# A change to a kernel

A Trainium2 kernel in raw Bass for eight cores. Each change is traced through the code before it is run; then its result is given, and at the end why.

## The inputs

The reference program's inputs, by name, type and shape, before any split over the cores:

~~~text
x: float32 [32, 100, 512]
ctx_4096: float32 [32, 1444, 512]
L0_attn_attn_qkvw: float32 [512, 1536]
L0_attn_attn_qkvb: float32 [1536]
L0_attn_attn_ow: float32 [512, 512]
L0_attn_attn_ob: float32 [512]
L0_xattn_wq: float32 [512, 512]
L0_xattn_wk: float32 [128, 512]
L0_xattn_wv: float32 [128, 512]
L0_xattn_wo: float32 [512, 512]
L0_xattn_ln_w: float32 [512]
L0_ffn_gate_wq: int32 [1792, 512]
L0_ffn_gate_scale: float32 [1792]
L0_ffn_up_wq: int32 [1792, 512]
L0_ffn_up_scale: float32 [1792]
L0_ffn_down_wq: int32 [512, 1792]
L0_ffn_down_scale: float32 [512]
~~~

## The kernel

This version passes the check below. Parts that the changes do not touch are left out, as marked.

~~~python
from contextlib import ExitStack
import concourse.bass as bass
from concourse import mybir
F32 = mybir.dt.float32
F32R = mybir.dt.float32r
I32 = mybir.dt.int32
ALU = mybir.AluOpType
ACT = mybir.ActivationFunctionType
AX = mybir.AxisListType
CORES, ALL_BATCHES = 8, 32
BATCH, SEQ, HID = ALL_BATCHES // CORES, 100, 512
TOK = BATCH * SEQ
CTX = 1444
HEADS, HD = 32, 16
KV = 8
REP = HEADS // KV
FFN = 1792
EARLY = 12
P = 128
CH = HID // P
EPS = 1e-5
SCALE = 0.25
VW = HD + 1
UN = [484, 480, 480]
UNITS = len(UN)
U0 = [sum(UN[:u]) for u in range(UNITS)]
UT = 4
KTN = [UN[k // UT] // UT for k in range(UNITS * UT)]
KT = len(KTN)
K0 = [sum(KTN[:k]) for k in range(KT)]
KTW, UW = max(KTN), max(UN)
TERMS = 3
STACK = TERMS * HD
PAIRS = 2
HALVES = KV // (2 * PAIRS)
GROUPS = 2 * PAIRS
PARTS = BATCH * HALVES
ROW = 64
COLS = REP * SEQ
GROUP_FULL, GROUP_REST = divmod(COLS, P)
FULL, REST = 2 * GROUP_FULL, 2 * GROUP_REST
PER_PAIR = FULL * UNITS
MAXIMA = PAIRS * (PER_PAIR + 1)
UR = CTX // UNITS + 1
R0 = [0, UR, CTX - UR]
# ... lines 46 to 52 stand in the diff
        nc.tensor.matmul(out, ah, bh, start=first and n == 0, stop=False)
        nc.tensor.matmul(out, ah, bl, start=False, stop=False)
        last = nc.tensor.matmul(out, al, bh, start=False, stop=end and n == len(lhs) - 1)
    return last
def load_key_stacks(queue, keys, kparts, part, loaded):
    for group in range(2):
        for r, kind in enumerate((0, 0, 1)):
# ... lines 60 to 74 stand in the diff
        to = queries[at:at + 2, part * PAIRS:(part + 1) * PAIRS, :].bitcast(F32)
        for a in range(PAIRS):
            first = (group * PAIRS + a) * 2 * GROUP_FULL
            queue.dma_start(to[:, a, 0:GROUP_FULL * P], rows[first:first + 2 * GROUP_FULL, :].bitcast(F32)).then_inc(loaded, 16)
            queue.dma_start(to[:, a, GROUP_FULL * P:COLS], rest[a:a + 1, :, group * GROUP_REST:(group + 1) * GROUP_REST].bitcast(F32)
                            ).then_inc(loaded, 16)
def column(pair, tile):
    group, tile = divmod(tile, GROUP_FULL)
    return (group * PAIRS + pair) * GROUP_FULL + tile
def maximum(n):
    h, i = divmod(n, MAXIMA)
    if i >= PAIRS * PER_PAIR:
        return h, i - PAIRS * PER_PAIR, FULL, 0
    pair, i = divmod(i, PER_PAIR)
    i, group = divmod(i, 2)
    tile, unit = divmod(i, UNITS)
    return h, pair, group * GROUP_FULL + tile, unit
def scores_to_reduce(nc, out, queries, rest_queries, keys, tile, unit):
    if tile < FULL:
        group, tile = divmod(tile, GROUP_FULL)
        rows = slice(ROW * group, ROW * group + STACK)
        return nc.tensor.matmul(out[:, 0:UN[unit]], queries[rows, tile * P:(tile + 1) * P], keys[rows, U0[unit]:U0[unit] + UN[unit]],
                                start=True, stop=True)
    for unit in range(UNITS):
        at = (UNITS - 1 - unit) * REST
        done = nc.tensor.matmul(out[0:UNITS * REST, 0:UR], rest_queries[:, at:at + UNITS * REST], keys[:, R0[unit]:R0[unit] + UR],
# ... lines 101 to 120 left out
def encode_schedule():
# ... lines 122 to 126 left out
    def maxima(count):
        nonlocal reduced
        end = min(reduced + count, MAXIMA)
        steps.extend([("max", n) for n in range(reduced, end)])
        if reduced < end == MAXIMA:
# ... lines 132 to 178 left out
    steps += [("queries", m) for m in range(CH)] + [("weights", 2)]
# ... lines 180 to 223 left out
    assert reduced == MAXIMA
    return steps
def encode(nc, x, xT, ctxT, wqkv, bqk, bv, wout, bout, wqT, lnw, wkvT, head_mask, stage, xT_f, bv_b, bqk_b, mask, prob, xT_h, xT_l, w_h, w_l, xb,
           vaug, kst0, kst1, qst0, qrest0, mrow, mrest, kst1_in, kst1_ones, mrow_in, x1_out, qparts, kparts):
    schedule = encode_schedule()
    ring = Ring([s for s in schedule if s[0] in ("keys", "queries", "values", "turn", "tokens", "tokens_turned", "project",
# ... lines 230 to 237 left out
    with ExitStack() as ctx:
        def sb(name, shape, dt):
            return ctx.enter_context(nc.sbuf_tensor("e_" + name, shape, dt))
        def sem(name):
            return ctx.enter_context(nc.semaphore("e_" + name))
# ... lines 243 to 263 left out
        nsplit = sb("nsplit", [P, 2 * PAIRS, 2, GROUP_FULL], F32R)
        prest = sb("prest", [UNITS * REST, PAIRS], F32)
        nmax = sb("nmax", [P, PAIRS * FULL], F32)
        nrest = sb("nrest", [PAIRS, REST], F32)
# ... lines 268 to 282 left out
        ps_x = ctx.enter_context(nc.psum_tensor("e_ps_x", [P, 2, 512], F32))
# ... lines 284 to 320 left out
        ve_done = sem("ve_done")
        rstd_done = sem("rstd_done")
        x1_done = sem("x1_done")
        x1_sent = [sem(f"x1_sent{i}") for i in range(2)]
        ssq_done = sem("ssq_done")
        me_done = sem("me_done")
        rrms_done = sem("rrms_done")
        hn_done = sem("hn_done")
        hT_high = sem("hT_high")
        q0_high = sem("q0_high")
        q0_sent = sem("q0_sent")
        kst0_ready = sem("kst0_ready")
# ... lines 333 to 338 stand in the diff
        nrest_done = sem("nrest_done")
        mrest_high = sem("mrest_high")
        mrest_done = sem("mrest_done")
        pieces = [wqkv[:, :, HID:2 * HID], wqkv[:, :, 0:HID], wqkv[:, :, 2 * HID:3 * HID], wout, wqT]
        before = [None, None, ("keys", CH - 1), ("queries", CH - 1), ("values", BATCH - 1)]
        first_use = {("keys", 0): 0, ("queries", 0): 1, ("values", 0): 2, ("project", 0): 3, ("early_queries", 0): 4}
        CTX_HALF = 4
        def half_of(piece, h):
            n = 2 * piece + h
            return n if n < CTX_HALF else n + 1
        def tokens4(ps):
            return ps[:, 0:4 * SEQ].rearrange("p (c q) -> p c q", c=4)
        def batch(b):
            return slice(b * SEQ, (b + 1) * SEQ)
        def in_bank(head):
            chunk, rest = divmod(head, 8)
            return (rest // 2) * 4 + chunk * 2 + rest % 2
# ... lines 356 to 363 left out
        def ctx_columns(u):
            return slice(U0[u % UNITS], U0[u % UNITS] + UN[u % UNITS])
        block = ctx.enter_context(nc.Block())
        @block.sync
        def _(sp):
            def load_half(n, src):
                if n >= WS:
                    sp.wait_ge(w_split, n - WS + 1)
                sp.dma_start(stage[:, n % WS, :].rearrange("p (c n) -> p c n", c=src.shape[1]), src).then_inc(w_in[n % WS], 16)
# ... lines 373 to 384 left out
            for h in range(2):
                rows = slice(2 * h, 2 * h + 2)
                sp.dma_start(xT_f[:, rows, :], xT[:, rows, :]).then_inc(xT_in[h], 16)
                load_half(h, pieces[0][:, rows, :])
# ... lines 389 to 404 left out
            for step, *at in schedule:
# ... lines 406 to 423 left out
                        load_x(b + 2)
                elif step == "early_keys":
                    for i in range(2):
                        sp.wait_ge(kp_sent[i], 2 * 16 * ((units_sent + 1 - i) // 2))
                    sp.wait_ge(kst0_ready, 1)
                    load_key_stacks(nc.sync, kst0, kparts[0], 0, kst0_in)
                elif step == "early_queries" and at[0] == CH - 1:
                    for m in range(CH):
                        wait_read(sp, ("early_queries", m))
                    for part, q in enumerate((q0_h, q0_l)):
                        sp.dma_start(qparts[part, 0].rearrange("c p t -> p c t"), q[:, :, :].bitcast(F32)).then_inc(q0_sent, 16)
# ... lines 435 to 441 stand in the diff
                    load_maxima_rows(nc.sync, qst0, 0, mrow, mrest, mrow_in)
                elif step == "second_keys":
                    sp.wait_ge(kst1_ones, 1)
                    load_key_stacks(nc.sync, kst1, kparts[0], 1, kst1_in)
            for i in range(2):
                sp.wait_ge(x1_sent[i], 16 * (BATCH // 2))
                sp.wait_ge(kp_sent[i], 2 * 16 * (CTX_UNITS // 2))
        @block.tensor
        def _(pe):
            def use(step):
                i = ring.bank(step)
# ... lines 453 to 455 left out
            def some_features(out, m, slot, tokens, chunks):
                at = slice(m * P, (m + 1) * P)
                return triple(nc, out, [(w_h[:, slot, c, at], w_l[:, slot, c, at]) for c in chunks],
                              [(xT_h[:, c, tokens], xT_l[:, c, tokens]) for c in chunks], first=0 in chunks, end=CH - 1 in chunks)
            def features(step, slot, tokens=slice(0, TOK), chunks=range(CH)):
                out, full = use(step)
                some_features(out[:, tokens], step[1], slot, tokens, chunks).then_inc(full, 1)
            def half_keys(m):
                assert ring.before(("keys", m)) == 0
                pe.wait_ge(w_split, 1)
                some_features(ps_x[:, ring.bank(("keys", m)), 0:TOK], m, 0, slice(0, TOK), range(CH // 2))
# ... lines 467 to 469 left out
            def turn_rows(step, src):
                out, full = use(step)
                for c in range(CH):
                    done = nc.tensor.transpose(out[:, c * SEQ:(c + 1) * SEQ], src[:, c * P:(c + 1) * P], ident[0:SEQ, 0:SEQ])
                done.then_inc(full, 1)
            def scores(b, n):
                if (b, n) > (0, 0):
                    pe.wait_ge(o_read, 2 * b + n)
                if (b, n) == (0, 0):
                    for m in range(CH):
                        wait_read(pe, ("keys", m))
                        wait_read(pe, ("queries", m))
                for two in range(2):
                    for m in range(2):
                        for r in range(2 * two, 2 * two + 2):
                            rows = slice(32 * r, 32 * r + 32)
                            done = nc.tensor.matmul(ps_s[0:SEQ, r, m * 2 * SEQ:(m + 1) * 2 * SEQ], qT[rows, 2 * n + m, batch(b)],
                                                    kdiag[rows, 2 * n + m, :, batch(b)], start=True, stop=True)
# ... lines 488 to 518 left out
            def ctx_keys(n):
# ... lines 520 to 526 left out
                ctx_share(ps_k, slice(0, P), n)
            def ctx_values(n):
                ctx_share(ps_v, slice(P, 2 * P), n).then_inc(cx_used, 1)
# ... lines 530 to 540 left out
            for s in schedule:
# ... lines 542 to 550 left out
                elif step == "queries":
# ... lines 552 to 565 left out
                elif step == "project":
                    wait_read(pe, ("tokens_turned", at[0]))
                    hidden(s, [(oT_h[:, c, :], oT_l[:, c, :]) for c in range(CH)], 1)
                elif step == "normed_turned":
                    pe.wait_ge(hn_done, at[0] + 1)
                    turn_rows(s, hn)
                elif step == "early_queries":
                    wait_read(pe, ("normed_turned", 0))
                    features(s, 0, batch(0))
                elif step == "max":
                    if at[0] == 0:
# ... lines 577 to 582 stand in the diff
                    pe.wait_ge(nsplit_done, 1)
                    out, full = use(s)
                    nc.tensor.transpose(out[0:2 * PAIRS * FULL, 0:P], nsplit[:, :, :, :].rearrange("p g r t -> p (g r t)").bitcast(F32), ident[:, :])
                    nc.tensor.transpose(out[0:PAIRS, P:P + UNITS * REST], prest[:, :], ident[0:UNITS * REST, 0:UNITS * REST]
                                        ).then_inc(full, 1)
                elif step == "ctx":
                    ctx_keys(*at)
                elif step == "ctx_values":
                    ctx_values(*at)
                elif step == "ctx_turned":
                    turn_values(s)
        @block.scalar
        def _(act):
            def weights(piece, *half):
# ... lines 597 to 599 left out
                for h in half or range(2):
                    n = half_of(piece, h)
                    act.wait_ge(w_in[n % WS], 16 * (n // WS + 1))
                    nc.scalar.copy(w_h[:, slot, 2 * h:2 * h + 2, :], stage[:, n % WS, :].rearrange("p (c n) -> p c n", c=2)).then_inc(w_high, 1)
            def turn(step):
# ... lines 605 to 608 left out
                nc.scalar.copy(pT[:, j % 2], tokens4(ps_x[0:SEQ, ring.bank(step), :])).then_inc(x_read[ring.bank(step)], 1)
            for s in schedule:
# ... lines 611 to 613 left out
                elif step == "inputs":
                    rows = slice(2 * at[0], 2 * at[0] + 2)
                    act.wait_ge(xT_in[at[0]], 16)
                    nc.scalar.copy(xT_h[:, rows, :], xT_f[:, rows, :]).then_inc(in_high, 1)
                elif step == "ctx_weights":
                    act.wait_ge(w_in[CTX_HALF % WS], 16 * (CTX_HALF // WS + 1))
                    nc.scalar.copy(wkv_h[:, :, :], stage[:, CTX_HALF % WS, :].rearrange("p (c n) -> p c n", c=CH)).then_inc(w_high, 1)
                elif step == "split" and not on_pool(at[0]):
# ... lines 622 to 627 left out
                    nc.scalar.copy(cx_h[:, n % CX, 0:w], cx_f[:, n % CF, 0:w]).then_inc(act_high, 1)
                elif step == "ctx_read":
# ... lines 630 to 634 left out
                    nc.scalar.copy(kp_l[:, u % 2, 0:w], ps_k[:, 0:w]).then_inc(k_read, 1)
                    if u > 0:
                        wait_full(act, ("ctx_turned", u - 1))
                    nc.scalar.copy(vT[:, 0:w], ps_v[:, 0:w]).then_inc(vT_done, 1)
                elif step == "ctx_turned":
# ... lines 640 to 643 left out
                    nc.scalar.copy(vaug[0:w, u // UNITS, k:k + UT, :, 0:HD],
                                   ps_x[0:w, ring.bank(s), :].rearrange("p (t g d) -> p t g d", t=UT, g=KV)
                                   ).then_inc(x_read[ring.bank(s)], 1)
                elif step == "exp":
                    b, n, two = at
                    heads = slice(two * HALF_HEADS // 2, (two + 1) * HALF_HEADS // 2)
# ... lines 650 to 653 left out
                elif step == "weigh" and at[2] == QUADS - 1:
# ... lines 655 to 658 left out
                    nc.scalar.copy(oT[:, n, :].rearrange("p (j q) -> p j q", j=QUADS), ps_o).then_inc(o_read, 1)
                elif step == "tokens_turned":
# ... lines 661 to 665 left out
                    nc.scalar.copy(oT_h[:, :, :], tokens4(ps_x[:, ring.bank(s), :])).then_inc(oT_high, 1)
                elif step == "norm":
                    act.wait_ge(x1_done, at[0] + 1)
                    if at[0] > 0:
                        wait_full(act, ("normed_turned", at[0] - 1))
                    nc.scalar.activation(hn[:, :], x1[:, at[0] % 2, :], ACT.Square, scale=HID ** -0.5,
                                         accum_out=ssq[:, :]).then_inc(ssq_done, 1)
                elif step == "normed_turned":
                    wait_full(act, s)
                    nc.scalar.copy(xT_h[:, :, batch(at[0])], tokens4(ps_x[:, ring.bank(s), :])).then_inc(hT_high, 1)
                elif step == "early_queries":
# ... lines 677 to 682 stand in the diff
                slot = piece % 2
                for h in half or range(2):
                    n = half_of(piece, h)
                    dve.wait_ge(w_high, n + 1)
                    nc.vector.tensor_tensor(w_l[:, slot, 2 * h:2 * h + 2, :], stage[:, n % WS, :].rearrange("p (c n) -> p c n", c=2),
                                            w_h[:, slot, 2 * h:2 * h + 2, :].bitcast(F32), ALU.subtract).then_inc(w_split, 1)
            def softmax(b, n):
                for two in range(2):
                    i = 2 * (2 * b + n) + two
                    heads = slice(two * HALF_HEADS // 2, (two + 1) * HALF_HEADS // 2)
                    s = ps_s[0:SEQ, 2 * two:2 * two + 2, 0:4 * SEQ].rearrange("p r (h k) -> p r h k", h=4)
# ... lines 694 to 707 left out
            def tokens(step):
# ... lines 709 to 712 left out
                nc.vector.reciprocal(sums, o[:, :, HD]).then_inc(rsum_done, 1)
# ... lines 714 to 716 left out
                nc.vector.tensor_tensor(otok[:, n * 256:(n + 1) * 256].rearrange("p (h d) -> p h d", d=HD), o[:, :, 0:HD],
                                        sums.unsqueeze(2).to_broadcast([SEQ, HALF_HEADS, HD]), ALU.mult
                                        ).then_inc(x_read[ring.bank(step)], 1)
            for s in schedule:
# ... lines 721 to 723 left out
                elif step == "inputs":
                    rows = slice(2 * at[0], 2 * at[0] + 2)
                    dve.wait_ge(in_high, at[0] + 1)
                    nc.vector.tensor_tensor(xT_l[:, rows, :], xT_f[:, rows, :], xT_h[:, rows, :].bitcast(F32), ALU.subtract).then_inc(in_split, 1)
# ... lines 728 to 740 left out
                elif step == "queries":
# ... lines 742 to 745 left out
                elif step == "values":
# ... lines 747 to 750 left out
                    nc.vector.tensor_tensor(vself[:, at[0], :, 0:HD], ps_x[0:SEQ, ring.bank(s), :].rearrange("p (h d) -> p h d", h=HEADS),
# ... lines 752 to 794 left out
                elif step == "max":
# ... lines 796 to 801 left out
                    else:
                        nc.vector.reduce_max(prest[:, pair:pair + 1], scores[0:UNITS * REST, 0:UR], AX.X).then_inc(x_read[ring.bank(s)], 1)
                    if n == MAXIMA - 1:
# ... lines 805 to 809 left out
                        nc.vector.tensor_copy(nsplit[:, :, 0, :], nmax[:, :].rearrange("p (g t) -> p g t", t=GROUP_FULL)).then_inc(nhigh_done, 1)
                        dve.wait_ge(nhigh_done, 1)
                        nc.vector.tensor_tensor(nsplit[:, :, 1, :], nmax[:, :].rearrange("p (g t) -> p g t", t=GROUP_FULL),
                                                nsplit[:, :, 0, :].bitcast(F32), ALU.subtract).then_inc(nsplit_done, 1)
                elif step == "turn_maxima":
                    turned = ps_x[0:2 * PAIRS * FULL, ring.bank(s), 0:P]
                    rest = ps_x[0:PAIRS, ring.bank(s), P:P + UNITS * REST].rearrange("p (u c) -> p c u", u=UNITS)
                    wait_full(dve, s)
                    nc.vector.tensor_reduce(nrest[:, :], rest, AX.X, ALU.max, negate=True).then_inc(nrest_done, 1)
# ... lines 819 to 824 left out
        def _(pool):
            nc.gpsimd.memset(zeros[:, :], 0.0).then_inc(const_done, 1)
            identity(nc, pool, ident[:, :], zeroed).then_inc(const_done, 1)
            nc.gpsimd.memset(vself[:, :, :, HD:VW], 1.0).then_inc(const_done, 1)
            nc.gpsimd.memset(vaug[:, :, :, :, HD:VW], 1.0).then_inc(const_done, 1)
# ... lines 830 to 832 left out
            for step, *at in schedule:
# ... lines 834 to 849 left out
                    u = at[0]
                    w = UN[u % UNITS]
                    pool.wait_ge(k_read, u + 1)
                    nc.gpsimd.tensor_copy(kp_h[:, u % 2, 0:w], kp_l[:, u % 2, 0:w]).then_inc(kp_high, 1)
                    pool.wait_ge(kp_high, u + 1)
                    nc.gpsimd.tensor_tensor(kp_l[:, u % 2, 0:w], kp_l[:, u % 2, 0:w], kp_h[:, u % 2, 0:w].bitcast(F32),
                                            ALU.subtract).then_inc(kp_low, 1)
                elif step == "early_keys":
                    pool.wait_ge(w_split, 2 * len(pieces) + 1)
                    nc.gpsimd.memset(kst0[:, :, :].bitcast(F32), 1.0).then_inc(kst0_ready, 1)
                    pool.wait_ge(in_split, 2)
                    wait_read(pool, ("queries", CH - 1))
                    wait_read(pool, ("values", BATCH - 1))
                    nc.gpsimd.memset(qrest0[:, :, :].bitcast(F32), 0.0).then_inc(qst0_ready, 1)
                elif step == "second_keys":
                    wait_full(pool, ("turn", BATCH - 1, 1, QUADS - 1))
                    nc.gpsimd.memset(kst1[:, :, :].bitcast(F32), 1.0).then_inc(kst1_ones, 1)
                elif step == "scores" and at[1] == 1:
                    b = at[0]
                    pool.wait_ge(const_in, 3 * 16)
                    pool.wait_ge(xb_in[b % 2], 16 * (b // 2 + 1))
                    nc.gpsimd.tensor_tensor(xb[:, b % 2, :], xb[:, b % 2, :], bout_b[:, :], ALU.add).then_inc(xb_done, 1)
                elif step == "project":
                    b = at[0]
                    pool.wait_ge(mv_done, b + 1)
                    nc.gpsimd.tensor_tensor(ve[:, :], mv[:, 1:2], eps[:, :], ALU.add).then_inc(ve_done, 1)
                    pool.wait_ge(ve_done, b + 1)
                    nc.gpsimd.tensor_tensor(rstd[:, :], ve[:, :], half[:, :], ALU.pow).then_inc(rstd_done, 1)
# ... lines 878 to 883 left out
class FeedMemory:
    STAGES = 4
    HOLD = 4
    def __init__(self, nc, ctx):
        def sb(name, shape, dt):
            return ctx.enter_context(nc.sbuf_tensor("f_" + name, shape, dt))
        TILES = FFN // P
# ... lines 891 to 907 left out
def feed_forward(nc, y, down_h, raw, lows, x2, x2T_h, x2T_l, gate_h, up_h, low_flag, gate_in, gscale, up_in, uscale, down_in, dscale, y_out):
    def build(m, ctx, minus_half, eps):
        def sb(name, shape, dt):
            return ctx.enter_context(nc.sbuf_tensor("f_" + name, shape, dt))
        def sem(name):
            return ctx.enter_context(nc.semaphore("f_" + name))
        TILES = FFN // P
        PIECES = 3
# ... lines 916 to 921 left out
        UNITS = [(tile, 0, BATCH - 1) for tile in range(PRE)] + [(tile, BATCH - 1, BATCH) for tile in range(PRE)]
# ... lines 923 to 941 left out
        raw_in = [[sem(f"raw_in{i}_{k}") for k in range(PIECES)] for i in range(2)]
# ... lines 943 to 986 left out
        def sync(sp, pv_done, steps):
# ... lines 988 to 996 left out
            with sp.Else():
                sp.wait_ge(pv_done, steps)
                for j, (tile, first, end) in enumerate(UNITS):
                    for piece, kind in enumerate(KINDS):
                        if j >= 2:
                            sp.wait_ge(low_done, (j - 2) * PIECES + piece + 1)
                        sp.dma_start(raw[:, j % 2, piece, :], sources[kind][tile]).then_inc(raw_in[j % 2][piece], 16)
                    if first == 0:
# ... lines 1005 to 1008 left out
        def tensor(pe, low, turn_outputs, turn_tokens, project, turn_normed, x2_split):
            def weights(j, piece):
                wait_ready(pe, KINDS[piece], UNITS[j][0])
                if low:
                    pe.wait_ge(low_done, j * PIECES + piece + 1)
                return high(KINDS[piece], UNITS[j][0]), lows[:, j % 2, piece, :]
            def features(ps, j, piece):
                tile, first, end = UNITS[j]
                tokens = slice(first * SEQ, end * SEQ)
                out = ps[:, j % 2, 0:(end - first) * SEQ]
                w_high, w_low = weights(j, piece)
                for c in range(CH):
                    cols = slice(c * P, (c + 1) * P)
# ... lines 1022 to 1032 left out
            def output(j, b):
                tile, first, end = UNITS[j]
                w_high, w_low = high(KINDS[2], tile), lows[:, j % 2, 2, :]
                tokens = slice((b - first) * SEQ, (b - first + 1) * SEQ)
# ... lines 1037 to 1087 left out
        def scalar(act):
            def make_ready(n):
                act.wait_ge(w_in[n % STAGES], 16 * (n // STAGES + 1))
                nc.scalar.copy(high(*WEIGHTS[n]), stage[:, n % STAGES, :]).then_inc(w_high, 1)
            act.wait_ge(scale_in, 32)
            for j, (tile, first, end) in enumerate(UNITS):
# ... lines 1094 to 1096 left out
                columns = slice(0, (end - first) * SEQ)
                nc.scalar.activation(act_g[:, j % 2, columns], ps_g[:, j % 2, columns], ACT.Silu, scale=gs[:, tile:tile + 1]).then_inc(g_act, 1)
                if first == 0:
# ... lines 1100 to 1104 left out
        def vector(dve, low, chain_outputs, chain_tokens, chain_residual, chain_norm, chain_normed):
# ... lines 1106 to 1114 left out
            def hidden(j):
                tile, first, end = UNITS[j]
                columns = slice(0, (end - first) * SEQ)
# ... lines 1118 to 1199 left out
            add(2)
            deviation(3)
            deviation(2)
        return FeedForward(sync, load_first, tensor, scalar, vector, pool, none_low)
    return build
def attend(nc, vaug, kst0, kst1, qst0, qrest0, kst1_in, kst1_ones, first_mrow_in, xT_h, xT_l, wq_h, wq_l, qparts, kparts, x1_in, wo, gate_in, up_in, down_in, size_scratch, x2, x2T_h, x2T_l, gate_h, up_h, low_flag, feed):
    with ExitStack() as ctx:
        def sb(name, shape, dt):
            return ctx.enter_context(nc.sbuf_tensor("c_" + name, shape, dt))
        def sem(name):
            return ctx.enter_context(nc.semaphore("c_" + name))
# ... lines 1211 to 1217 stand in the diff
        PIECES = [("wo", c, None) for c in range(CH)] + [(kind, tile, src) for tile in range(TILES) for kind, src in
                                                          (("gate", gate_in), ("up", up_in), ("down", down_in))]
        STAGES = 3
        LOW_AT, FLAG_AT = 7 * KT + 3, 7 * KT + 8
        def square_at(i):
            return 8 + (i - CH) * 19 // 10
        def to_keep(i):
            kind, at, _ = PIECES[i]
            return kind == "wo" or kind != "down" and at < EARLY
        def kept(i):
            return sum(to_keep(n) for n in range(i + 1))
# ... lines 1229 to 1233 left out
        qst = [qst0] + [sb(f"qst{b}", [P, KV // 2, COLS], F32R) for b in range(1, QB)]
        sb("spare1", [P, KV // 2 * COLS], F32)
        qrest = [qrest0] + [sb(f"qrest{b}", [P, KV // 2, REST_COLS], F32R) for b in range(1, QB)]
        prob = sb("prob", [KTW, 2, GROUPS, REP * SEQ], F32)
        pmax = sb("pmax", [P, 2, PAIRS * FULL, UNITS], F32)
        prest = sb("prest", [UNITS * REST, 2, PAIRS], F32)
        nmax = sb("nmax", [P, PAIRS * FULL], F32)
        nrest = sb("nrest", [PAIRS, REST], F32)
        nsplit = sb("nsplit", [P, 2 * PAIRS, 2, GROUP_FULL], F32R)
        mrow = sb("mrow", [2 * PAIRS * FULL, P], F32R)
        mrest = sb("mrest", [PAIRS, 2, REST], F32R)
        oT = sb("oT", [P, REP * SEQ], F32)
        rsum = sb("rsum", [SEQ, HH], F32)
        otok = sb("otok", [SEQ, HALVES, HID // HALVES], F32)
# ... lines 1248 to 1266 left out
        zeros = qrest0[0:1, :, :].rearrange("p a n -> p (a n)")[:, UNITS * REST:UNITS * REST + P]
        finite = qrest0[0:1, :, :].rearrange("p a n -> p (a n)")[:, 0:COLS]
        ps_st = ctx.enter_context(nc.psum_tensor("c_ps_st", [P, PAIRS, 2, 512], F32))
        ps_mx = ctx.enter_context(nc.psum_tensor("c_ps_mx", [P, MX, 512], F32))
        ps_pv = ctx.enter_context(nc.psum_tensor("c_ps_pv", [P, 512], F32))
        zeroed = sem("zeroed")
        const_done = sem("const_done")
        q_zeroed = [sem(f"q_zeroed{b}") for b in range(QB)]
        k_ones = [None, kst1_ones] + [sem(f"k_ones{i}") for i in range(2, SLOTS)]
        kst_in = [sem("kst_in0"), kst1_in] + [sem(f"kst_in{i}") for i in range(2, SLOTS)]
        f_full = sem("f_full")
# ... lines 1278 to 1283 stand in the diff
        m_full = sem("m_full")
        nhigh_done = sem("nhigh_done")
        nsplit_done = sem("nsplit_done")
        nrest_done = sem("nrest_done")
        mrest_high = sem("mrest_high")
        mrest_done = sem("mrest_done")
        mrow_in = sem("mrow_in")
        st_full = [sem(f"st_full{i}") for i in range(PAIRS)]
        exp_done = [sem(f"exp_done{i}") for i in range(PAIRS)]
        pv_done = sem("pv_done")
        pv_read = sem("pv_read")
        o_full = sem("o_full")
# ... lines 1296 to 1317 left out
        def taken_by(s):
            if s < KT - LEAD:
                return MAXIMA + AHEAD + max(0, -(-(s + 1) * (MAXIMA - AHEAD) // (KT - LEAD)))
            return min(PARTS * MAXIMA, MAXIMA + -(-(s + 1 + LEAD) * MAXIMA // KT))
        def taken(s):
            return range(taken_by(s - 1), taken_by(s))
        def maxima_of(s):
            return next((h for h in range(1, PARTS) if taken_by(s - 2) < MAXIMA * (h + 1) <= taken_by(s - 1)), None)
        def step_work(s):
            h, k = divmod(s, KT)
# ... lines 1328 to 1333 left out
            if h % HALVES == 0 and h > 0 and k in AFTER:
                parts[2] = [(AFTER[k], h // HALVES - 1)] + parts[2]
# ... lines 1336 to 1341 left out
        first = []
        for m in range(CH):
            first += [("features", m)] + [("max", MAXIMA + m * AHEAD // CH + n) for n in range(AHEAD // CH)]
        in_turn = first + [use for s in range(STEPS) for part in step_work(s) for use in part]
# ... lines 1346 to 1349 left out
        def loads(n, slots):
            return n // slots + (n % slots > 0)
        def load_piece(queue, i):
            kind, at, src = PIECES[i]
            if kind == "wo":
                queue.dma_start(stage[:, i % STAGES, :].bitcast(F32), wo[:, at, :]).then_inc(piece_in[i % STAGES], 16)
            else:
                queue.dma_start(stage[:, i % STAGES, :], src[at]).then_inc(piece_in[i % STAGES], 16)
        block = ctx.enter_context(nc.Block())
        @block.sync
        def _(sp):
            def load_keys(h):
                b, part = divmod(h, HALVES)
                if h >= SLOTS:
                    for i in range(PAIRS):
                        sp.wait_ge(st_full[i], KT * (h - SLOTS + 1))
                elif h > 1:
                    sp.wait_ge(k_ones[h], 1)
                load_key_stacks(nc.sync, kst[h % SLOTS], kparts[b], part, kst_in[h % SLOTS])
            def load_queries(b):
                if b == 1:
                    sp.wait_ge(q_sent, 2 * 16 * CH)
                if b < QB:
                    sp.wait_ge(q_zeroed[b], 1)
# ... lines 1374 to 1380 stand in the diff
                sp.wait_ge(mrest_done, h)
                load_maxima_rows(nc.sync, qst[b % QB], part, mrow, mrest, mrow_in)
            def load_x1(b):
                if b > 0:
                    sp.wait_ge(mx_read, place["proj", b - 1] + 1)
                sp.dma_start(x1[:, :], x1_in[b]).then_inc(x1_in_sb, 16)
            def load_pieces(pieces):
                for i in pieces:
                    if i >= STAGES:
                        sp.wait_ge(piece_kept, i - STAGES + 1)
                    load_piece(nc.sync, i)
            def send_queries(m):
                sp.wait_ge(mx_read, place["features", m] + 1)
                for part, q in enumerate((q_h, q_l)):
                    sp.dma_start(qparts[part, 1:, m].rearrange("b p t -> p b t"),
# ... lines 1396 to 1403 left out
            for h in range(PARTS):
                if h > 0 and h + SLOTS - 1 < PARTS:
                    load_keys(h + SLOTS - 1)
                b = h // HALVES + QB - 1
                if h % HALVES == 0 and QB <= b < BATCH:
                    load_queries(b)
                if h % HALVES == 1 and h > 1:
                    load_x1(h // HALVES)
                if h + 1 < PARTS:
                    load_maxima(h + 1)
                if h == LOW_AT // KT:
                    for i in range(PAIRS):
                        sp.wait_ge(st_full[i], KT * (PARTS - 2))
# ... lines 1417 to 1424 left out
        def _(pe):
# ... lines 1426 to 1428 left out
                    pe.wait_ge(mx_read, i)
                elif i >= MX:
                    pe.wait_ge(mx_read, i - MX + 1)
                return bank_of(use)
            def take_maximum(n):
                h, pair, tile, unit = maximum(n)
                b, part = divmod(h, HALVES)
                if n % MAXIMA == 0:
                    if b > 0:
                        pe.wait_ge(qst_in[b % QB], 16 * QST_DMAS * loads(b, QB))
                    pe.wait_ge(kst_in[h % SLOTS], 16 * KST_DMAS * loads(h, SLOTS))
# ... lines 1440 to 1445 stand in the diff
            def features(m):
                bank = to_bank(("features", m))
                at = slice(m * P, (m + 1) * P)
                triple(nc, ps_mx[:, bank, 0:TOK - SEQ], [(wq_h[:, c, at], wq_l[:, c, at]) for c in range(CH)],
                       [(xT_h[:, c, SEQ:TOK], xT_l[:, c, SEQ:TOK]) for c in range(CH)]).then_inc(f_full, 1)
            def turn_maxima(h):
                pe.wait_ge(nsplit_done, h)
                bank = to_bank(("turn", h))
                nc.tensor.transpose(ps_mx[0:2 * PAIRS * FULL, bank, 0:P], nsplit[:, :, :, :].rearrange("p g r t -> p (g r t)").bitcast(F32),
                                    ident[:, :])
                nc.tensor.transpose(ps_mx[0:PAIRS, bank, P:P + UNITS * REST], prest[:, h % 2, :],
                                    ident[0:UNITS * REST, 0:UNITS * REST]).then_inc(m_full, 1)
            def scores(s, pair):
                h, k = divmod(s, KT)
# ... lines 1460 to 1466 left out
                for group in range(2):
                    rows = slice(ROW * group, ROW * group + STACK + 2)
                    done = nc.tensor.matmul(ps_st[0:KTN[k], pair, group, 0:COLS], kst[h % SLOTS][rows, pair, K0[k]:K0[k] + KTN[k]],
                                            qst[h // HALVES % QB][rows, h % HALVES * PAIRS + pair, :], start=True, stop=True)
                done.then_inc(st_full[pair], 1)
            def values(s):
                h, k = divmod(s, KT)
                b, part = divmod(h, HALVES)
# ... lines 1475 to 1478 left out
                for c in range(GROUPS):
                    done = nc.tensor.matmul(ps_pv[32 * c:32 * c + VW, 0:REP * SEQ], vaug[0:KTN[k], b, k, GROUPS * part + c, :],
                                            prob[0:KTN[k], s % 2, c, :], start=k == 0, stop=k == KT - 1)
# ... lines 1482 to 1488 left out
            def turn_rows(step, src, full):
                bank = to_bank(step)
                for c in range(CH):
                    done = nc.tensor.transpose(ps_mx[:, bank, c * SEQ:(c + 1) * SEQ], src[:, c * P:(c + 1) * P], ident[0:SEQ, 0:SEQ])
                done.then_inc(full, 1)
            def turn_tokens(b):
                pe.wait_ge(mx_read, place["out", HALVES * b + HALVES - 1] + 1)
# ... lines 1496 to 1512 left out
            for kind, at in first:
# ... lines 1514 to 1529 left out
                for kind, at in parts[3]:
                    fill[kind](at)
            def x2_split():
                pe.wait_ge(mx_read, place["x2_turned", BATCH - 1] + 1)
            with pe.If(none_low):
                ffn.tensor(pe, False, turn_outputs, turn_tokens, project, turn_normed, x2_split)
            with pe.Else():
                ffn.tensor(pe, True, turn_outputs, turn_tokens, project, turn_normed, x2_split)
        @block.scalar
        def _(act):
            def read_output(h):
                act.wait_ge(pv_done, KT * (h + 1))
# ... lines 1542 to 1547 stand in the diff
                nc.scalar.copy(high, ps_mx[:, bank_of(step), 0:CH * SEQ].rearrange("p (c q) -> p c q", c=CH)).then_inc(high_done, 1)
            def tokens_high(b):
                if b > 0:
                    act.wait_ge(proj_full, b)
                turned_high(("o_turned", b), oT_full, oT_high, oT_h[:, :, :])
            def normed_high(b):
                if b == 0:
                    act.wait_ge(q_sent, 2 * 16 * CH)
                turned_high(("x2_turned", b), x2T_full, x2T_high, x2T_h[:, :, b * SEQ:(b + 1) * SEQ])
            highs = {"o_turned": tokens_high, "x2_turned": normed_high}
            for s in range(STEPS):
                h, k = divmod(s, KT)
                for pair in range(PAIRS):
                    act.wait_ge(st_full[pair], s + 1)
                    if s >= 2:
                        act.wait_ge(pv_done, s - 1)
                    nc.scalar.activation(prob[0:KTN[k], s % 2, 2 * pair:2 * pair + 2, :], ps_st[0:KTN[k], pair, :, 0:REP * SEQ],
# ... lines 1565 to 1570 stand in the diff
                for i in range(CH, len(PIECES)):
                    if square_at(i) + 1 == s and i + STAGES < len(PIECES):
                        act.wait_ge(squared, i - CH + 1)
                        act.wait_ge(piece_kept, kept(i))
                        load_piece(nc.scalar, i + STAGES)
                    if square_at(i) == s:
                        act.wait_ge(piece_in[i % STAGES], 16 * (i // STAGES + 1))
                        if i > CH:
                            act.wait_ge(squared, i - CH)
                        nc.scalar.activation(squares[:, :], stage[:, i % STAGES, :], ACT.Square, accum_out=size[:, i - CH:i - CH + 1]
                                             ).then_inc(squared, 1)
            read_output(PARTS - 1)
            ffn.scalar(act)
        @block.vector
        def _(dve):
            def take_maximum(n):
                h, pair, tile, unit = maximum(n)
                bank = bank_of(("max", n))
                dve.wait_ge(mx_full, n - MAXIMA + 1)
                if n % MAXIMA == 0 and h > 2:
# ... lines 1591 to 1593 left out
                else:
                    out, scores = prest[:, h % 2, pair:pair + 1], ps_mx[0:UNITS * REST, bank, 0:UR]
                nc.vector.reduce_max(out, scores, AX.X).then_inc(mx_read, 1)
                if n % MAXIMA == MAXIMA - 1:
# ... lines 1598 to 1602 left out
                    nc.vector.tensor_copy(nsplit[:, :, 0, :], nmax[:, :].rearrange("p (g t) -> p g t", t=GROUP_FULL)).then_inc(nhigh_done, 1)
                    dve.wait_ge(nhigh_done, h)
                    nc.vector.tensor_tensor(nsplit[:, :, 1, :], nmax[:, :].rearrange("p (g t) -> p g t", t=GROUP_FULL),
# ... lines 1606 to 1613 left out
            def split_maxima(h):
                bank = bank_of(("turn", h))
                turned = ps_mx[0:2 * PAIRS * FULL, bank, 0:P]
                rest = ps_mx[0:PAIRS, bank, P:P + UNITS * REST].rearrange("p (u c) -> p c u", u=UNITS)
# ... lines 1618 to 1620 left out
                nc.vector.tensor_reduce(nrest[:, :], rest, AX.X, ALU.max, negate=True).then_inc(nrest_done, 1)
# ... lines 1622 to 1626 left out
            def outputs(h):
# ... lines 1628 to 1631 left out
                nc.vector.reciprocal(rsum[:, :].rearrange("p (i c) -> p i c", i=REP), o[:, :, :, HD]).then_inc(rsum_done, 1)
                dve.wait_ge(rsum_done, h + 1)
                b, part = divmod(h, HALVES)
                if b > 0:
                    dve.wait_ge(oT_full, b)
                nc.vector.tensor_tensor(otok[:, part].rearrange("p (c i d) -> p i c d", c=GROUPS, i=REP), o[:, :, :, 0:HD],
                                        rsum[:, :].rearrange("p (i c) -> p i c", i=REP).unsqueeze(3).to_broadcast([SEQ, REP, GROUPS, HD]),
# ... lines 1639 to 1651 left out
            def split_normed(b):
                tokens = slice(b * SEQ, (b + 1) * SEQ)
# ... lines 1654 to 1669 left out
            def low_parts(_):
                dve.wait_ge(squared, len(PIECES) - CH)
# ... lines 1672 to 1687 left out
        def _(pool):
# ... lines 1689 to 1695 left out
            for b in range(1, QB):
                nc.gpsimd.memset(qrest[b][:, :, :].bitcast(F32), 0.0).then_inc(q_zeroed[b], 1)
            def keep(i):
                kind, at, _ = PIECES[i]
                pool.wait_ge(piece_in[i % STAGES], 16 * (i // STAGES + 1))
                if kind != "wo":
                    if at == 0:
                        pool.wait_ge(f_full, CH)
                    high = gate_h if kind == "gate" else up_h
                    nc.gpsimd.tensor_copy(high[:, at, :], stage[:, i % STAGES, :]).then_inc(piece_kept, 1)
                    return
                piece = stage[:, i % STAGES, :].bitcast(F32)
                nc.gpsimd.tensor_copy(wo_h[:, at, :], piece).then_inc(wo_high, 1)
                pool.wait_ge(wo_high, at + 1)
                nc.gpsimd.tensor_tensor(wo_l[:, at, :], piece, wo_h[:, at, :].bitcast(F32), ALU.subtract).then_inc(piece_kept, 1)
            def deviation(b):
                pool.wait_ge(mv_done, b + 1)
                nc.gpsimd.tensor_tensor(ve[:, :], mv[:, 1:2], eps[:, :], ALU.add).then_inc(ve_done, 1)
                pool.wait_ge(ve_done, b + 1)
                nc.gpsimd.tensor_tensor(rstd[:, :], ve[:, :], minus_half[:, :], ALU.pow).then_inc(rstd_done, 1)
            def before_piece(b):
                step = (b + 1) * HALVES * KT + next(k for k, kind in AFTER.items() if kind == "proj")
                return next((i for i in range(CH, len(PIECES)) if square_at(i) >= step + 4), len(PIECES))
            for i in range(len(PIECES)):
                for b in range(BATCH):
                    if before_piece(b) == i:
                        deviation(b)
                if to_keep(i):
                    keep(i)
            for b in range(BATCH):
                if before_piece(b) == len(PIECES):
                    deviation(b)
            ffn.pool(pool)
def program(nc, x, xT, ctxT, wqkv, bqk, bv, wout, bout, wqT, lnw, wkvT, head_mask, wo, gate, gscale, up, uscale, down, dscale, y):
    def scratch(name, shape, dt):
        return nc.dram_tensor(name, shape, dt, kind="Internal").ap()
    x1 = scratch("x1_scratch", (BATCH, SEQ, HID), F32)
    qparts = scratch("qparts_scratch", (2, BATCH, CH, P, SEQ), F32)
    kparts = scratch("kparts_scratch", (BATCH, 2, P, CTX), F32)
    low = scratch("low_scratch", (P, 1), F32)
    with ExitStack() as ctx:
# ... lines 1737 to 1741 left out
        vaug = sb("vaug", [KTW, BATCH, KT, KV, VW], F32)
# ... lines 1743 to 1754 left out
        qst0 = sb("qst0", [P, KV // 2, COLS], F32R)
        sb("spare0", [P, KV // 2 * COLS], F32)
        qrest0 = sb("qrest0", [P, KV // 2, REST_COLS], F32R)
# ... lines 1758 to 1761 left out
        mrest = sb("mrest0", [PAIRS, 2, REST], F32R)
# ... lines 1763 to 1774 left out
        with ExitStack() as before:
            early("e_over", [P, 2 * CH * TOK + 4 * CH * HID + 2 * HID - 2 * EARLY * HID])
            encode(nc, x, xT, ctxT, wqkv, bqk, bv, wout, bout, wqT, lnw, wkvT, head_mask, stage, xT_f, bv_b, bqk_b, mask, prob, xT_h, xT_l,
                   w_h, w_l, xb, vaug, kst0, kst1, qst0, qrest0, mrow, mrest, kst1_in, kst1_ones, mrow_in,
                   x1, qparts, kparts)
# ... lines 1780 to 1783 left out
        attend(nc, vaug, kst0, kst1, qst0, qrest0, kst1_in, kst1_ones, mrow_in, xT_h, xT_l, w_h[:, 0], w_l[:, 0], qparts, kparts, x1, wo,
               gate, up, down, low, x2, x2T_h, x2T_l, gate_h, up_h, low_flag,
               feed_forward(nc, y_sb, down_h, raw, lows, x2, x2T_h, x2T_l, gate_h, up_h, low_flag, gate, gscale, up, uscale, down, dscale, y))
def kernel(**inputs):
# ... lines 1788 to 1800 left out
    shared = {
# ... lines 1802 to 1806 left out
        "wqT": by_rows(a["L0_xattn_wq"].reshape(KV, REP, HD, HID).transpose(0, 2, 1, 3).reshape(HID, HID).T),
        "lnw": a["L0_xattn_ln_w"],
        "wkvT": by_rows(np.concatenate([a["L0_xattn_wk"], a["L0_xattn_wv"]], axis=0).T),
        "head_mask": (np.arange(P)[:, None] // HD % 2 == np.arange(2)[None, :]).astype(np.float32),
# ... lines 1811 to 1821 left out
        for core in range(CORES):
# ... lines 1823 to 1828 left out
~~~

## The check

Each version is built for the chip and then run in the instruction-level simulator with its race detector on. The run must end, and the outputs must be finite and agree with the reference within bounds. A version can fail by a data race, a semaphore race, a deadlock, NaN or inf, wrong values, a read of memory that it has not written, or a refusal by the build. The simulator fills memory that was never written with NaN and refuses most reads of bytes that still belong to an earlier tile. The race detector takes semaphore waits and drains, with what follows from them, as order. Queue order serves between TensorE's matmuls and transposes, except in the row-tile case below; on another engine it does not order a compute instruction's write after an earlier compute instruction's read, whatever the distance. It also counts as data races, when nothing orders them, two engines on one PSUM bank and 32-partition quadrant, reads included; two matmuls from different row tiles of one tiling mode into one bank and quadrant; and two Pool instructions in which different Q7 cores both read or both write the same 16 partitions, the cores being counted from each operand's start partition. A wait on an engine's compute instruction covers its earlier compute instructions. Most reads of SBUF or PSUM bytes last written under another tensor's name are refused, padding included.

## Change 1, to the kernel above

~~~diff
--- before.py
+++ after.py
@@ -46,7 +46,7 @@
 REST_COLS = (2 * UNITS - 1) * REST
 MROW_DMAS = 2 * 2 * 2
 KST_DMAS = 2 * TERMS
-QST_DMAS = 2 * 2 * TERMS
+QST_DMAS = 2 * TERMS
 def triple(nc, out, lhs, rhs, first=True, end=True):
     last = None
     for n, ((ah, al), (bh, bl)) in enumerate(zip(lhs, rhs)):
@@ -60,15 +60,18 @@
             at = ROW * group + HD * r
             src = kparts[kind].rearrange("(h a g d) k -> h g d a k", h=HALVES, a=PAIRS, g=2)
             queue.dma_start(keys[at:at + HD].bitcast(F32), src[part, group]).then_inc(loaded, 16)
-def load_query_stacks(queue, queries, rest_queries, qparts, b, loaded):
+def load_query_stacks(queue, queries, qparts, b, loaded):
     for group in range(2):
         for r, kind in enumerate((0, 1, 0)):
             at = ROW * group + HD * r
             src = qparts[kind, b].rearrange("a (g d i) t -> g d a (i t)", g=2, i=REP)[group]
             queue.dma_start(queries[at:at + HD, :, :].bitcast(F32), src).then_inc(loaded, 16)
-            first = (UNITS - 1) * REST + group * GROUP_REST
-            rest = rest_queries[at:at + HD, :, first:first + GROUP_REST].bitcast(F32)
-            queue.dma_start(rest, src[:, :, GROUP_FULL * P:COLS]).then_inc(loaded, 16)
+def copy_rest_queries(nc, queries, rest_queries, copied):
+    for group in range(2):
+        rows = slice(ROW * group, ROW * group + STACK)
+        first = (UNITS - 1) * REST + group * GROUP_REST
+        nc.scalar.copy(rest_queries[rows, :, first:first + GROUP_REST], queries[rows, :, GROUP_FULL * P:COLS].bitcast(F32)
+                              ).then_inc(copied, 1)
 def load_maxima_rows(queue, queries, part, rows, rest, loaded):
     for group in range(2):
         at = ROW * group + STACK
@@ -333,6 +336,7 @@
         qst0_ready = sem("qst0_ready")
         kst0_in = sem("kst0_in")
         qst0_in = sem("qst0_in")
+        qrest0_copied = sem("qrest0_copied")
         nmax_done = sem("nmax_done")
         nhigh_done = sem("nhigh_done")
         nsplit_done = sem("nsplit_done")
@@ -435,7 +439,7 @@
                 elif step == "load_queries":
                     sp.wait_ge(q0_sent, 2 * 16)
                     sp.wait_ge(qst0_ready, 1)
-                    load_query_stacks(nc.sync, qst0, qrest0, qparts, 0, qst0_in)
+                    load_query_stacks(nc.sync, qst0, qparts, 0, qst0_in)
                 elif step == "turn_maxima":
                     wait_read(sp, ("turn_maxima", 0))
                     sp.wait_ge(mrest_done, 1)
@@ -577,6 +581,8 @@
                         pe.wait_ge(kst0_in, 16 * KST_DMAS)
                         pe.wait_ge(qst0_in, 16 * QST_DMAS)
                     _, pair, tile, unit = maximum(at[0])
+                    if at[0] == PAIRS * PER_PAIR:
+                        pe.wait_ge(qrest0_copied, 2)
                     out, full = use(s)
                     scores_to_reduce(nc, out, qst0[:, pair, :], qrest0[:, pair, :], kst0[:, pair, :], tile, unit).then_inc(full, 1)
                 elif step == "turn_maxima":
@@ -677,6 +683,10 @@
                     wait_full(act, ("project", 1))
                     wait_full(act, s)
                     nc.scalar.mul(q0_h[:, at[0], :], ps_x[:, ring.bank(s), 0:SEQ], SCALE).then_inc(q0_high, 1)
+                elif step == "max" and at[0] == MAXIMA // 2:
+                    act.wait_ge(qst0_ready, 1)
+                    act.wait_ge(qst0_in, 16 * QST_DMAS)
+                    copy_rest_queries(nc, qst0, qrest0, qrest0_copied)
         @block.vector
         def _(dve):
             def weights(piece, *half):
@@ -1211,7 +1221,7 @@
         HH = GROUPS * REP
         SLOTS = 3
         STEPS = PARTS * KT
-        LEAD = 5
+        LEAD = 6
         AHEAD = 8
         QB = 2
         TILES = FFN // P
@@ -1278,6 +1288,7 @@
         q_high = sem("q_high")
         q_sent = sem("q_sent")
         qst_in = [sem(f"qst_in{b}") for b in range(QB)]
+        qrest_copied = sem("qrest_copied")
         mx_full = sem("mx_full")
         mx_read = sem("mx_read")
         nmax_done = sem("nmax_done")
@@ -1374,7 +1385,7 @@
                 else:
                     for i in range(PAIRS):
                         sp.wait_ge(st_full[i], KT * HALVES * (b - QB + 1))
-                load_query_stacks(nc.sync, qst[b % QB], qrest[b % QB], qparts, b, qst_in[b % QB])
+                load_query_stacks(nc.sync, qst[b % QB], qparts, b, qst_in[b % QB])
             def load_maxima(h):
                 b, part = divmod(h, HALVES)
                 sp.wait_ge(mx_read, place["turn", h] + 1)
@@ -1440,6 +1451,8 @@
                 bank = to_bank(("max", n))
                 if n % MAXIMA == 0 and h < SLOTS:
                     pe.wait_ge(k_ones[h], 1)
+                if n % MAXIMA == PAIRS * PER_PAIR and b > 0:
+                    pe.wait_ge(qrest_copied, 2 * b)
                 at = part * PAIRS + pair
                 scores_to_reduce(nc, ps_mx[:, bank, :], qst[b % QB][:, at, :], qrest[b % QB][:, at, :], kst[h % SLOTS][:, pair, :],
                                  tile, unit).then_inc(mx_full, 1)
@@ -1542,6 +1555,11 @@
                 if h > 0:
                     act.wait_ge(o_full, h)
                 nc.scalar.copy(oT[:, :], ps_pv[:, 0:REP * SEQ]).then_inc(pv_read, 1)
+            def rest_queries(b):
+                if b < QB:
+                    act.wait_ge(q_zeroed[b], 1)
+                act.wait_ge(qst_in[b % QB], 16 * QST_DMAS * loads(b, QB))
+                copy_rest_queries(nc, qst[b % QB], qrest[b % QB], qrest_copied)
             def turned_high(step, full, high_done, high):
                 kind, b = step
                 act.wait_ge(full, b + 1)
@@ -1565,6 +1583,8 @@
                                          ACT.Exp).then_inc(exp_done[pair], 1)
                 if k == 0 and h > 0:
                     read_output(h - 1)
+                if k == 0 and h % HALVES == 1 and h // HALVES + 1 < BATCH:
+                    rest_queries(h // HALVES + 1)
                 for kind, at in step_work(s)[2]:
                     if kind in ("o_turned", "x2_turned"):
                         highs[kind](at)
~~~

### Trace

1. Hunks in order.
 - `QST_DMAS` falls from 12 to 6.
 - `load_query_stacks` loses its DMA into `rest_queries`. The new `copy_rest_queries` issues two ScalarE copies from `queries` to `rest_queries`.
 - Encode: new semaphore `qrest0_copied`; the call loses `qrest0`; PE waits `qrest0_copied` for 2 at max 36; ACT copies at max 19.
 - Attend: `LEAD` goes 5 to 6; new semaphore `qrest_copied`; the load call loses `qrest`; PE waits for `2 * b`; ACT gets `rest_queries(b)`, called at k == 0 of odd h.

2. Constants. COLS = 400, GROUP_FULL = 3, GROUP_REST = 16, REST = 32, FULL = 6, PER_PAIR = 18, MAXIMA = 38, KT = 12, HALVES = 2, PARTS = 8, STEPS = 96, REST_COLS = 160. The loader issues 2 groups × 3 kinds = 6 DMAs, each `then_inc(loaded, 16)`, so 96 per load. `16 * QST_DMAS` = 96, which agrees.

3. Does the copy move the same elements? The removed DMA wrote columns `first:first + GROUP_REST`, first = 64 + 16·group, from `src[:, :, 384:400]`. The copy reads `queries[rows, :, 384:400]`, which was filled from that same `src`. Rows are 0:48 and 64:112, exactly the three stacks of 16. Both sides are [48, 4, 16]. All source rows are written by the DMAs, under the same tensor. Values are equal provided the output conversion is harmless.

4. Is it legal, and does F32R output change the numbers? ScalarE reads and writes SBUF with partitions from dim 0, start 0 or 64, later steps inside a row. Input is F32 by bitcast and output F32R, as with `nc.scalar.copy(w_h...)`. The high part was rounded when `q0_h` was written by ACT, so a second rounding leaves it alone. The line writing the low part is left out; at worst it is an unrounded low part that the F32R matmul would read. No gross error follows.

5. Encode, writes to `qrest0`. Pool runs `memset(qrest0...).then_inc(qst0_ready, 1)`; ACT has `act.wait_ge(qst0_ready, 1)`, then `qst0_in` ≥ 96, then two copies to disjoint rows, counting to 2. PE waits for 2 at n = 36. `maximum(36)` gives tile FULL, the first use of `rest_queries`; n = 0 to 35 take the `tile < FULL` branch and never read it. n = 37 follows on the PE queue. Closed.

6. Could ACT stall the encode ring? ACT waits at ("max", 19) for the load that PE already awaits at ("max", 0). That load needs `q0_sent` and `qst0_ready`. `q0_sent` needs ACT's early_queries work, and the load itself needs no maximum. PE's new wait at 36 needs only ACT up to position 19. Exactly one ("max", 19) exists, as `reduced` runs to MAXIMA. The placing of "load_queries" is in left-out lines, but PE's wait at max 0 already binds it. No cycle appears.

7. `load_maxima_rows` writes `qst0` at rows 48:50 and 112:114. Does it collide with ACT's source read? The copied rows end at 48 and 112, so the bytes are disjoint.

8. Attend, when ACT copies. `k == 0 and h % HALVES == 1`: h = 1 gives b = 1 at step 12, h = 3 gives b = 2 at step 36, h = 5 gives b = 3 at step 60; h = 7 fails `4 < BATCH`. Counts become 2, 4, 6, matching `2 * b`. `loads(1,2)` = 1, `loads(2,2)` = 1, `loads(3,2)` = 2, so the waits are 96 on qst_in[1], 96 on qst_in[0], 192 on qst_in[1]. Encode's batch 0 load used `qst0_in`, a different semaphore, so 96 for b = 2 is right.

9. Does PE reach a rest maximum before ACT can copy? That would deadlock, as ACT's copy at step 12 follows the exps of step 12, which need PE's scores(12). With LEAD = 6, for s < 6 `taken_by(s)` = 46 + 5(s+1): 51, …, 76 at s = 5. For s ≥ 6 it is 38 + ceil((s+7)·38/12): s = 6 gives 80, s = 16 gives 111, s = 17 gives 114. The first gated maximum, h = 2, is n = 112, taken at s = 17, five steps after the copy. For b = 2, n = 188 needs ceil((s+7)·38/12) ≥ 151, so s = 41 against 36. For b = 3, n = 264 gives s = 65 against 60. Closed with five steps each time.

10. Do the loads arrive for the earlier maxima? Batch 1 starts at n = 76, s = 6, needing `load_queries(1)`; the sync loop calls `load_queries` only for b ≥ 2, so this call sits in left-out lines ahead of it. It depends on `q_sent`, fed by features in `first`. Batch 2 starts at n = 152, s = 30; SP loads it after st_full ≥ 24. Batch 3 starts at n = 228, s = 54, against st_full ≥ 48. Keys: h = 3 starts at s = 18 against st_full ≥ 12; h = 4 at s = 30 against 24.
 SP passes `load_maxima(2)` first: `taken_by(17)` = 114 puts turn 2 at s = 18. Turn 4 lands at s = 42, before batch 3's load. No cycle.

11. Does LEAD break maxima buffers? h = 1 ends at s = 5, its turn falls at s = 6, and scores of h = 1 begin at step 12. `pmax` and `prest` are double by `h % 2`, and h = 2 starts writing slot 0 while h = 1 sits in slot 1. h = 3 reuses slot 1 at s = 18, behind the `h > 2` wait, whose body is left out; turn 1 lies 12 steps back. `mrow_in` for h = 2 comes after turn 2 at step 18, past PE's need at step 12, so counts do not mix.

12. Race on `qrest` reuse. ACT's b = 2 copy overwrites qrest[0]; PE's last rest reads of batch 0 are n = 74 and 75, at s = 5. ACT waits `qst_in[0]`, whose DMA SP issued after st_full ≥ 24, so after those matmuls; the Trainium skill's tensor engine page states that matmuls start and complete in program order. For b = 3, reads of qrest[1] end with n = 151 at s = 30, before st_full ≥ 48. For b = 1, `q_zeroed[1]` orders the memset.

13. Race on the copy's source. The b = 3 load overwrites qst[1], which ACT read at step 12. SP waits st_full ≥ 48. PE waited `qrest_copied` ≥ 2 at n = 112, s = 17, before scores(47), so ACT's read is ordered. For qst0, encode's PE wait at max 36 orders ACT's read long before the b = 2 load. Closed.

14. `zeros` and `finite` are views of `qrest0` on partition 0. `zeros` covers flat columns 96:224: pair 0 columns 96:160 and pair 1 columns 0:64, which miss the copied 64:96. `finite` covers 0:400 and does include copied columns. It is already written when attend begins. Its use is in left-out lines; a PE read between step 30 and the copy at step 36 would be newly unordered, but no printed line shows one.

15. Could ACT's wait at step 36 or 60 starve PE? The awaited loads rest on st_full ≥ 24 and ≥ 48, already produced, and PE itself needs them at steps 30 and 54. ACT finds them landed or coming.

16. Weighing. Counts, shapes and the order memset → copy → matmul → reload close. The riskiest access is ACT's write into `qrest[b % QB]`: `act.wait_ge(qst_in[b % QB], 16 * QST_DMAS * loads(b, QB))` orders it after the old reads, and `pe.wait_ge(qrest_copied, 2 * b)` before the new. The residue is the unseen use of `finite`. A pass is forecast.

Verdict before the run: it passes the check (chance of passing: 85 in 100).

### Result

The version passed the check. It also gave the right result on a Trainium2 chip.

## Why change 1 passed

A near version failed with a data race:

~~~text
RaceCondition: Serialization hazard (Pool instruction with Q7 core 4 reading SBUF partitions 64-79 then Pool instruction with Q7 core 0 reading SBUF partitions 64-79): the earlier instruction is Pool instruction #113 and engine Pool is only synchronized with Pool instructions through #111 when the current instruction issues; two Q7 cores both reading, or both writing, the same 16 SBUF partitions at the same time can corrupt data and hang the Pool engine (seen on trn2 hardware). Make the Pool engine wait for the earlier instruction's completion before it issues the current one.
Earlier instruction:
[cut]
~~~

From that version to this one (the hunks that bear on the fault; 3 others are left out):

~~~diff
--- before.py
+++ after.py
@@ -71,5 +71,5 @@
         rows = slice(ROW * group, ROW * group + STACK)
         first = (UNITS - 1) * REST + group * GROUP_REST
-        nc.gpsimd.tensor_copy(rest_queries[rows, :, first:first + GROUP_REST], queries[rows, :, GROUP_FULL * P:COLS].bitcast(F32)
+        nc.scalar.copy(rest_queries[rows, :, first:first + GROUP_REST], queries[rows, :, GROUP_FULL * P:COLS].bitcast(F32)
                               ).then_inc(copied, 1)
 def load_maxima_rows(queue, queries, part, rows, rest, loaded):
@@ -868,8 +872,4 @@
                     wait_read(pool, ("values", BATCH - 1))
                     nc.gpsimd.memset(qrest0[:, :, :].bitcast(F32), 0.0).then_inc(qst0_ready, 1)
-                elif step == "max" and at[0] == MAXIMA // 2:
-                    pool.wait_ge(qst0_ready, 1)
-                    pool.wait_ge(qst0_in, 16 * QST_DMAS)
-                    copy_rest_queries(nc, qst0, qrest0, qrest0_copied)
                 elif step == "second_keys":
                     wait_full(pool, ("turn", BATCH - 1, 1, QUADS - 1))
@@ -1727,11 +1734,4 @@
                 pool.wait_ge(ve_done, b + 1)
                 nc.gpsimd.tensor_tensor(rstd[:, :], ve[:, :], minus_half[:, :], ALU.pow).then_inc(rstd_done, 1)
-            def rest_queries(b):
-                if b < QB:
-                    pool.wait_ge(q_zeroed[b], 1)
-                pool.wait_ge(qst_in[b % QB], 16 * QST_DMAS * loads(b, QB))
-                copy_rest_queries(nc, qst[b % QB], qrest[b % QB], qrest_copied)
-            def queries_before_piece(b):
-                return next(i for i in range(CH, len(PIECES)) if square_at(i) >= (b - 1) * HALVES * KT + 8)
             def before_piece(b):
                 step = (b + 1) * HALVES * KT + next(k for k, kind in AFTER.items() if kind == "proj")
@@ -1741,6 +1741,4 @@
                     if before_piece(b) == i:
                         deviation(b)
-                    if b > 0 and queries_before_piece(b) == i:
-                        rest_queries(b)
                 if to_keep(i):
                     keep(i)
~~~

Each copy takes two instructions, the second on `rows` 64:112. The easiest break was the engine that runs them. Pool compute instructions count Q7 cores from the operand's start partition, so that second copy gives partitions 64-79 to core 0, while an instruction starting at partition 0 and reaching them gives them to core 4. The decisive rule comes from the message: two cores both reading the same 16 partitions need the engine to wait for the earlier instruction to complete.

The near version issued `nc.gpsimd.tensor_copy(rest_queries[rows, ...` and named core 4, then core 0, on 64-79, with Pool synchronized only through #111 when #113 was the earlier instruction. The later one gives 64-79 to core 0, so its operand starts at partition 64; the copy for `group` 1 does, and no other printed Pool instruction does. The message names neither line. Its waits on `qst_in` or `qst0_in`, and on `q_zeroed` or `qst0_ready`, cover loads and memsets; none names the latest Pool reader.

Here `nc.scalar.copy(rest_queries[rows, ...` keeps both copies off the Q7 cores. The ordering still holds: ACT waits for the memset before a buffer's first copy and for every load count (96, or 192 for b = 3), and PE waits for `2 * b` (2 in encode) before a rest maximum.

The trace in hindsight. The forecast was right. Steps 5, 8, 9 and 12 decide it: the order memset, load, copy, matmul, reload, with counts 2, 4, 6. Step 4 checks the ScalarE operands, the choice that separates this version from the near one.

Step 12 is false where it says reads of qrest[1] "end with n = 151 at s = 30". `taken_by(28)` = 149 and `taken_by(29)` = 152, so n = 151 is taken at s = 29; the reload's wait for 48 still follows it.

Step 14 is false where it says that a PE read between step 30 and the copy at step 36 would be newly unordered. ACT waits `st_full[pair]` for 37 before that copy, so every PE read queued before the scores of step 36 is ordered ahead of it. The window to check for `finite` lies between those scores and PE's wait `exp_done[pair]` for 38, before the scores of step 38.

Steps 4, 6, 10, 11 and 14 leaned on left-out lines: rounding of the low part, the step order, `load_queries(1)`, the `h > 2` wait and `finite`. The pass shows no failure from any of them in the run.

To carry over. When a copy on a partition range that does not start at 0 is added to Pool, count the Q7 cores from that start and compare them with every earlier Pool instruction not yet waited for. When it goes to ScalarE instead, check the waits before the source read, before the consumer and before the reload.
